# Mean subtraction of the dense rows: three bf16 parts of the mean, turned once per step on TensorE, replacing the fp32 broadcast matmuls

A Trainium2 kernel in raw Bass, reviewed for correctness before it was run.

## The reference

~~~python
import numpy as np
import jax
import jax.numpy as jnp
def _softmax(x, axis=-1):
    return jax.nn.softmax(x, axis=axis)
def _gelu(x):
    return jax.nn.gelu(x, approximate=True)
def _silu(x):
    return jax.nn.silu(x)
def _sigmoid(x):
    return jax.nn.sigmoid(x)
def _layernorm(x, axis=-1, eps=1e-05):
    m = jnp.mean(x, axis=axis, keepdims=True)
    v = jnp.var(x, axis=axis, keepdims=True)
    return (x - m) / jnp.sqrt(v + eps)
def _scatter_add(tgt, idx, src, axis=0):
    return tgt.at[idx].add(src)
def _segment_sum(src, seg, n):
    return jax.ops.segment_sum(src, seg, n)
kernel_name = 'mk_gnn_preln_d1_gnn_r64_00b106'
def setup_inputs(seed: int=0):
    np.random.seed(seed)
    _w = jnp.asarray
    def _rec_inputs():
        import jax
        import jax.numpy as jnp
        _gk = jax.random.key(seed)
        x = -0.0003713 + 1 * jax.random.normal(jax.random.fold_in(_gk, 1), (100000, 128), jnp.float32)
        src = jax.random.randint(jax.random.fold_in(_gk, 2), (25000,), 0, 100000, jnp.int32)
        dst = jnp.minimum((100000 * jax.random.uniform(jax.random.fold_in(_gk, 3), (25000,)) ** 2.0).astype(jnp.int32), 99999)
        _o = jnp.argsort(dst, stable=True)
        src = src[_o]
        dst = dst[_o]
        return (x, src, dst)
    x, src, dst = _rec_inputs()
    def _L0_gnn_setup():
        import jax, jax.numpy as jnp
        import numpy as np
        N = 100000
        E = 15625
        D_IN = 128
        D_OUT = 128
        key = jax.random.key(seed)
        ks = jax.random.split(key, 6)
        ego_embedding = jax.random.normal(ks[0], (N, D_IN), dtype=jnp.float32)
        norm = jax.random.uniform(ks[1], (N, 1), dtype=jnp.float32)
        src = jax.random.randint(ks[2], (E,), 0, N, dtype=jnp.int32)
        dst = jax.random.randint(ks[3], (E,), 0, N, dtype=jnp.int32)
        s = 1.0 / np.sqrt(D_IN)
        W1 = jax.random.uniform(ks[4], (D_IN, D_OUT), dtype=jnp.float32, minval=-s, maxval=s)
        W2 = jax.random.uniform(ks[5], (D_IN, D_OUT), dtype=jnp.float32, minval=-s, maxval=s)
        return {'ego_embedding': ego_embedding, 'norm': norm, 'src': src, 'dst': dst, 'W1': W1, 'W2': W2}
    _L0_gnn_all = _L0_gnn_setup()
    _L0_gnn_in = {k: v for k, v in _L0_gnn_all.items() if k in ('W1', 'W2')}
    del _L0_gnn_all
    return {'x': x, 'src': src, 'dst': dst, 'L0_gnn_W1': _L0_gnn_in['W1'], 'L0_gnn_W2': _L0_gnn_in['W2']}
def reference(x, src, dst, L0_gnn_W1, L0_gnn_W2):
    import jax
    import jax.numpy as jnp
    def _L0_gnn_ref(ego_embedding, norm, src, dst, W1, W2):
        import jax, jax.numpy as jnp
        import numpy as np
        N = 100000
        E = 15625
        D_IN = 128
        D_OUT = 128
        h_src = ego_embedding[src]
        h_dst = ego_embedding[dst]
        msg = h_src @ W1 + h_src * h_dst @ W2
        msg = msg * (norm[src] * norm[dst])
        h_N = jax.ops.segment_sum(msg, dst, num_segments=N)
        h_N = h_N + ego_embedding @ W1
        h = jnp.where(h_N >= 0, h_N, 0.2 * h_N)
        nrm = jnp.sqrt(jnp.sum(h * h, axis=1, keepdims=True))
        h = h / jnp.maximum(nrm, 1e-12)
        return h
    deg = jnp.maximum(jax.ops.segment_sum(jnp.ones(dst.shape, jnp.float32), dst, num_segments=100000), 1.0)
    deg_isqrt = deg ** (-0.5)
    h = jnp.maximum(_layernorm(x, axis=-1), 0.0)
    x = x + _L0_gnn_ref(h, deg_isqrt[:, None], src, dst, L0_gnn_W1, L0_gnn_W2)
    return x
_drawn_inputs = setup_inputs
def setup_inputs(seed=0):
    import zlib
    import numpy as np
    out = dict(_drawn_inputs(seed))
    spreads = {}
    factors = {'L0_gnn_W2': 3.703}
    for name, (base, spread) in spreads.items():
        noise = np.random.default_rng([zlib.crc32(name.encode()), seed]).standard_normal(out[name].shape)
        drawn = base * np.exp(spread * noise) if base else spread * noise
        out[name] = jnp.asarray(drawn.astype(out[name].dtype))
    for name, factor in factors.items():
        out[name] = (out[name] * factor).astype(out[name].dtype)
    return out
~~~

## The kernel before

This version passed the check below.

Parts that the change does not touch are left out, as marked.

~~~python
from contextlib import ExitStack
import numpy as np
import concourse.bass as bass
from concourse import mybir
ALU = mybir.AluOpType
ACT = mybir.ActivationFunctionType
AX = mybir.AxisListType
F32 = mybir.dt.float32
F16 = mybir.dt.float16
BF16 = mybir.dt.bfloat16
I32 = mybir.dt.int32
P = 128
D = 128
EPS = 1e-5
NORM_MIN = 1e-12
SLOPE = 0.2
TD = 16
TE = 4
TS = TD + 2 * TE
NQ = TD // 4
BUFS = 4
XBUFS = 12
UN = 12
class Step:
# ... lines 25 to 28 left out
    def buf(self, d=0, n=BUFS):
        return (self.r + d) % n
    def dma(self, d=0, per=1, n=BUFS):
        return (self.blk * (UN // n) + ((self.r + d) // n + 1)) * (16 * per)
def gnn_preln_kernel(nc, x, src, dst, W1, W2, out):
    N = x.shape[0]
    E = src.shape[0]
    CH = P * TD
    STEPS = -(-N // CH)
    G = STEPS * TE
    assert G * P >= E and D == x.shape[1]
    LASTP = (N - (STEPS - 1) * CH) // TD
    assert (STEPS - 1) * CH + LASTP * TD == N
    Q = G // 2
    QW = 2 * P
    QF = E // QW
    QR = E - QF * QW
    assert QF == Q - 1 and 0 < QR < QW
    RW = G
    RL = E - (P - 1) * RW
    assert 0 < RL <= RW and 2 * RW + TE <= 512
    BEYOND = 1 << 17
    assert N < BEYOND
    PAD = float(1 << 20)
    AHEAD = 5
    LOOPS = (STEPS - 1 - AHEAD) // UN
    srcd = nc.dram_tensor("src_rows", [Q, QW], F32).ap()
    nfd = nc.dram_tensor("same_segment", [Q, QW], BF16).ap()
    GP = G * P
    CW = 4 * P
    padded = nc.dram_tensor("padded_edges", [2, GP], I32).ap()
    sdst = nc.dram_tensor("sorted_dst", [GP + 2, 1], I32).ap()
    ssrc = nc.dram_tensor("sorted_src", [GP + 2, 1], I32).ap()
    flagd = nc.dram_tensor("late_flag", [1, 1], I32).ap()
    lated = nc.dram_tensor("edge_rows", [Q * P, 2 * D], F32).ap()
    with ExitStack() as ctx:
        def sb(name, shape, dt=F32):
            return ctx.enter_context(nc.sbuf_tensor(name, shape, dt))
        def sem(name):
            return ctx.enter_context(nc.semaphore(name))
        def sems(name, n=BUFS):
            return [sem(f"{name}{i}") for i in range(n)]
        ident = sb("ident", [P, P])
        nident = sb("nident", [P, P])
        w1 = sb("w1", [P, D])
        w2 = sb("w2", [P, D])
        eps = sb("eps", [P, 1])
        ones = sb("ones", [1, 1])
        xin = sb("xin", [P, BUFS, TD * D])
        ybuf = sb("ybuf", [P, BUFS, TD * D])
        xo = sb("xo", [P, 2, TD * D])
        ct = sb("ct", [P, 2, 4 * D])
        xs = sb("xs", [P, XBUFS, TE, D])
        xd = sb("xd", [P, XBUFS, TE, D])
        srow = sb("srow", [P, BUFS, TE * P])
        ge = sb("ge", [P, 2, 2, TE * P], F16)
# ... lines 85 to 89 left out
        cnt = sb("cnt", [P, TE])
        deg = sb("deg", [P, TE])
        same = sb("same", [P, BUFS, TE * P], BF16)
        hs = sb("hs", [P, 2, TE, D])
        hd = sb("hd", [P, 2, TE, D])
        hdt = sb("hdt", [P, 2, TE * P])
        agg = sb("agg", [P, 2, TE * P])
        prod = sb("prod", [P, 2, TE * P])
        msg = sb("msg", [P, 2, TE * D])
        ye = sb("ye", [P, BUFS, TE * D])
        oe = sb("oe", [P, BUFS, TE, D])
        bst = sb("bst", [P, 2, TS * 3])
        mean = bst[:, :, 1::3]
        m2 = bst[:, :, 2::3]
        guard = sb("guard", [P, BUFS, TD + TE])
        sd = sb("sd", [P, 2 * TE])
        rs = sb("rs", [P, 2, 2 * TE])
        scs = sb("scs", [P, 2, 2 * TE])
        bia = sb("bia", [P, 2, 2 * TE])
        ss = sb("ss", [P, BUFS, TD + TE])
        d2 = sb("d2", [P, TD + 3 * TE])
        dd = sb("dd", [P, TD + 3 * TE])
        rd = sb("rd", [P, TD + 3 * TE])
        junk = sb("junk", [P, TD + TE, D], BF16)
        cjk = sb("cjk", [P, TE, RW], BF16)
# ... lines 115 to 148 left out
        pt = ctx.enter_context(nc.psum_tensor("pt", [P, 2, 512], F32))
        pu = ctx.enter_context(nc.psum_tensor("pu", [P, 2, 512], F32))
        pe_s = ctx.enter_context(nc.psum_tensor("pe_s", [P, 512], F32))
        pe_d = ctx.enter_context(nc.psum_tensor("pe_d", [P, 512], F32))
        pe_m = ctx.enter_context(nc.psum_tensor("pe_m", [P, 512], F32))
        pe_x = ctx.enter_context(nc.psum_tensor("pe_x", [P, 512], F32))
        turned = [pt[:, 0, :], pt[:, 1, :], pu[:, 0, :], pu[:, 1, :], pe_s[:], pe_d[:], pe_m[:], pe_x[:]]
        s_filled = sem("s_filled")
        s_nat = sem("s_nat")
        s_w = sem("s_w")
        s_zero = sem("s_zero")
        s_ident = sem("s_ident")
        s_iota = sem("s_iota")
        s_const = sem("s_const")
        s_ch = sem("s_ch")
        s_endc = sem("s_endc")
        s_carryrow = sem("s_carryrow")
        s_late = sem("s_late")
        s_ends = sem("s_ends")
        s_carry = sem("s_carry")
        s_firstc = sem("s_firstc")
        s_firsts = sem("s_firsts")
        s_totalrow = sem("s_totalrow")
        s_totals = sem("s_totals")
        s_natf = sem("s_natf")
        s_turn = sem("s_turn")
        s_idx = sem("s_idx")
# ... lines 176 to 209 left out
        sstaged = sem("sstaged")
        bn_done = sem("bn_done")
        edge_bn_done = sem("edge_bn_done")
        sd_ready = sem("sd_ready")
        rs_chain = sem("rs_chain")
        affine_ready = sem("affine_ready")
        relu_done = sem("relu_done")
        et_done = sem("et_done")
        hdt_done = sem("hdt_done")
        scan_done = sem("scan_done")
        prod_done = sem("prod_done")
        em_done = sem("em_done")
        msg_done = sem("msg_done")
        ye_done = sem("ye_done")
        t_done = sem("t_done")
        t_evac = sem("t_evac")
        m_done = sem("m_done")
        u_evac = sem("u_evac")
        y_done = sem("y_done")
        ss_done = sem("ss_done")
        d2_ready = sem("d2_ready")
        dd_ready = sem("dd_ready")
        rd_ready = sem("rd_ready")
        f_done = sem("f_done")
        late_got = sems("late_got", 2)
        late_put = sem("late_put")
        lstaged = sem("lstaged")
        def steps(eng, do, last):
            for i in range(UN):
                do(Step(0, i), i)
            with eng.Fori(1, LOOPS) as blk:
                for r in range(UN):
                    do(Step(blk, r), None)
            for i in range(LOOPS * UN, last + 1):
                do(Step(LOOPS, i - LOOPS * UN), i)
        def has(i, d):
            return i is None or 0 <= i + d < STEPS
        def whole(n):
            return [(0, n // 16 * 16), (n // 16 * 16, n)] if n % 16 else [(0, n)]
        def chunk(t, s, i, d):
            if i is not None and i + d == STEPS - 1:
                return t[(STEPS - 1) * CH:N, :].rearrange("(p t) f -> p (t f)", t=TD), whole(LASTP)
            return t[bass.ds(s(d) * CH, CH), :].rearrange("(p t) f -> p (t f)", t=TD), whole(P)
        def more(i, d):
            return 16 * (len(whole(LASTP)) - 1) if i is not None and i + d == STEPS - 1 else 0
        block = ctx.enter_context(nc.Block())
        @block.sync
        def _(sp):
# ... lines 258 to 316 left out
            for b in range(BUFS):
                n = len(range(b, STEPS, BUFS))
                sp.wait_ge(out_stored[b], 16 * n + (more(STEPS - 1, 0) if b == (STEPS - 1) % BUFS else 0))
                sp.wait_ge(late_stored[b], 16 * n)
        @block.gpsimd
        def _(pool):
            pool.memset(ident[:], 0.0).then_inc(s_zero, 1)
            pool.iota(iotai, pattern=[[1, QW]], base=0, channel_multiplier=0)
            pool.iota(rowi[:, 0:1], pattern=[[0, 1]], base=0, channel_multiplier=1).then_inc(s_iota, 1)
# ... lines 326 to 330 left out
            with pool.If(unsorted > 0):
# ... lines 332 to 347 left out
                def load_chunk(c):
                    pool.dma_start(crowi, padded[0, bass.ds(c * CW, CW)].rearrange("(o w) -> o w", o=1)
                                   .to_broadcast([P, CW])).then_inc(u_row, 16)
                load_chunk(0)
                with pool.Fori(1, GP // CW) as c:
# ... lines 353 to 356 left out
                def stage_group(g, b):
                    pool.tensor_copy(estage[:, b, :], ecol[:, bass.ds(g, 1), :].rearrange("p o c -> p (o c)")
                                     ).then_inc(u_staged, 1)
                def put_group(g, b, first=False, last=False):
                    if not first:
                        pool.wait_ge(u_put, g * 32)
# ... lines 363 to 386 left out
            row_limit = pool.to_reg(N - 1)
            def gather(to, rows, index, limit, done):
                pool.indirect_dma_start(out=to, out_offset=None, in_=rows,
                                        in_offset=bass.IndirectOffsetOnAxis(ap=index, axis=0),
                                        bounds_check=limit, oob_is_err=False).then_inc(done, 16)
            def scatter(rows, index, done):
                pool.indirect_dma_start(out=out, out_offset=bass.IndirectOffsetOnAxis(ap=index, axis=0),
                                        in_=rows, in_offset=None,
                                        bounds_check=row_limit, oob_is_err=False).then_inc(done, 16)
            def stage_gather(s, d):
                pool.tensor_copy(stage[:, s.buf(d, XBUFS), :],
# ... lines 398 to 403 left out
            def gather_rows(s, i, d):
# ... lines 405 to 409 left out
                if has(i, after):
                    used = s.buf(after, XBUFS)
                    pool.wait_ge(xs_got[used], s.dma(after, TE, XBUFS))
                    pool.wait_ge(xd_got[used], s.dma(after, TE, XBUFS))
                pool.wait_ge(staged, s(d + 1))
                if has(i, d + 1):
# ... lines 416 to 424 left out
            def do(s, i):
                if has(i, AHEAD):
                    gather_rows(s, i, AHEAD)
                if has(i, -3):
                    b = s.buf(-3)
                    pool.wait_ge(f_done, s(-2))
                    pool.wait_ge(out_stored[b], s.dma(-3) + more(i, -3))
                    if has(i, -4):
                        pool.wait_ge(out_stored[s.buf(-4)], s.dma(-4))
                    if has(i, -6):
                        pool.wait_ge(scattered[s.buf(-6)], s.dma(-6, TE))
                    pool.wait_ge(sstaged, s(-2))
                    if has(i, -2):
# ... lines 438 to 441 left out
            for b in range(BUFS):
                n = len(range(b, STEPS, BUFS))
                pool.wait_ge(scattered[b], 16 * TE * n)
                pool.wait_ge(out_stored[b], 16 * n + (more(STEPS - 1, 0) if b == (STEPS - 1) % BUFS else 0))
                pool.wait_ge(late_stored[b], 16 * n)
            pool.wait_ge(s_flag, 16)
            late = pool.value_load(flagd, min_val=0, max_val=1)
            with pool.If(late > 0):
                def bring(q, b):
                    pool.tensor_copy(lstage[:, b, :], idl[:, bass.ds(q, 1), :].rearrange("p o h -> p (o h)")
                                     ).then_inc(lstaged, 1)
                    pool.dma_start(lrow[:, b, :], lated[bass.ds(q * P, P), :]).then_inc(late_got[b], 16)
                def put(q, b, times, first=False, last=False):
                    pool.wait_ge(late_got[b], times * 16 + 16)
                    if not first:
# ... lines 457 to 464 left out
                with pool.Fori(0, Q // 2 - 1) as half:
                    put(half * 2 + 1, 1, half)
                    put(half * 2 + 2, 0, half + 1)
                put(Q - 1, 1, Q // 2 - 1, last=True)
                pool.wait_ge(late_put, 32 * Q)
            pool.nop()
        @block.vector
        def _(dve):
# ... lines 473 to 481 left out
            dve.memset(nat[:, 3, :], 0).then_inc(s_filled, 1)
            dve.memset(eps[:], EPS)
            dve.memset(ones[:], 1.0)
            dve.memset(rows, 0.0)
            dve.memset(onesq, 1.0)
            dve.memset(guard[:], NORM_MIN * NORM_MIN)
            dve.memset(d2[:], 1.0)
            dve.wait_ge(s_iota, 1)
            dve.tensor_scalar(ioq, iotai[0:Q, :], 1.0, None, ALU.add)
            chain(dve.tensor_scalar(rowi[:, 1:2], rowi[:, 0:1], 1, None, ALU.logical_shift_right))
            dve.tensor_scalar(lim[:], rowi[:, 1:2], float(CH), float(CH - 1), ALU.mult, ALU.add)
            dve.wait_ge(s_ident, 1)
            dve.tensor_scalar(nident[:], ident[:], -1.0, None, ALU.mult).then_inc(s_const, 1)
            dve.wait_ge(s_nat, 16 * (6 + 3 * len(whole(QF))))
            dve.scalar_tensor_tensor(flf, nat[:, 1, :], 0.0, nat[:, 0, :], ALU.add, ALU.is_gt, accum_out=ucol[:]
                                     ).then_inc(s_unsorted, 1)
            def local(chain):
                dve.tensor_copy(natf[:, 0, :], nat[:, 3, :])
                chain(dve.tensor_copy(df, nat[:, 0, :]))
                dve.tensor_scalar(natf[:, 1, :], df, float(N - 1), None, ALU.min)
                chain(dve.tensor_tensor(nf, nat[:, 0, :], nat[:, 1, :], ALU.is_equal))
                dve.tensor_tensor(nl, nat[:, 0, :], nat[:, 2, :], ALU.is_equal)
                dve.tensor_copy(nf16[:], nf)
                chain(dve.tensor_tensor_scan(cloc, nf, onesq, 0.0, ALU.mult, ALU.add))
                dve.tensor_copy(endc[:, 0:1], cloc[:, QW - 1:QW])
                dve.tensor_copy(endc[:, 2:3], nf[:, 0:1])
                dve.scalar_tensor_tensor(endc[:, 1:2], cloc[:, QW - 1:QW], float(QW), nf[:, 0:1],
                                         ALU.is_equal, ALU.mult)
                chain(dve.tensor_tensor(fsm, cloc, ioq, ALU.is_equal))
                chain(dve.tensor_scalar(flf, df, lim[:, 0:1], None, ALU.is_gt))
                chain(dve.tensor_tensor(natf[:, 7, :], flf, nl, ALU.max))
                chain(dve.scalar_tensor_tensor(natf[:, 3, :], natf[:, 7, :], PAD, df, ALU.mult, ALU.add))
                chain(dve.tensor_scalar(natf[:, 7, :], flf, -1.0, 1.0, ALU.mult, ALU.add))
                chain(dve.tensor_tensor(flf, natf[:, 7, :], nl, ALU.max))
                chain(dve.scalar_tensor_tensor(natf[:, 4, :], flf, PAD, df, ALU.mult, ALU.add))
                chain(dve.tensor_scalar(flf, natf[:, 4, :], float(N), None, ALU.is_lt))
                chain(dve.tensor_reduce(endc[:, 4:5], flf, AX.X, ALU.max))
            dve.wait_ge(s_unsorted, 1)
            local(chain)
# ... lines 521 to 525 left out
            with dve.If(unsorted > 0):
# ... lines 527 to 545 left out
                with dve.Fori(0, GP // CW) as c:
# ... lines 547 to 555 left out
                    for k in range(4):
                        dve.wait_ge(u_ch, c * each + (before + 1 + G + k))
                        dve.scalar_tensor_tensor(cjunk, crowf, dcf[:, bass.ds(c * 4 + k, 1)], masks[:, k, :],
                                                 ALU.is_equal, ALU.mult, accum_out=tie[:, k:k + 1]).then_inc(u_ch, 1)
                    dve.wait_ge(u_ch, c * each + (before + 1 + G + 4))
                    dve.tensor_tensor(rank, rank, cacc, ALU.add).then_inc(u_ch, 1)
                    dve.wait_ge(u_ch, c * each + (before + 2 + G + 4))
                    dve.tensor_tensor(rank[:, bass.ds(c * 4, 4)], rank[:, bass.ds(c * 4, 4)], tie, ALU.add
                                      ).then_inc(u_ch, 1)
                dve.wait_ge(u_ch, GP // CW * each + before)
                dve.tensor_scalar(ecol[:, :, 0], rank, 1.0, None, ALU.add).then_inc(u_rank, 1)
                dve.wait_ge(u_rank, 1)
                dve.wait_ge(u_back, 96)
# ... lines 569 to 581 left out
            chain(dve.tensor_tensor_scan(rows[0:1, 3, 0:Q], rows[0:1, 1, 0:Q], rows[0:1, 0, 0:Q], 0.0,
                                         ALU.mult, ALU.add))
            dve.tensor_tensor(rows[0:1, 4, 1:Q], rows[0:1, 2, 1:Q], rows[0:1, 3, 0:Q - 1], ALU.mult).then_inc(s_carryrow, 1)
            dve.wait_ge(s_carry, 1)
            chain(dve.tensor_copy(flr[:], pe_d[0:Q, 0:1]))
# ... lines 587 to 597 left out
            dve.tensor_tensor_scan(rows[0:1, 8, Q - 1::-1], rows[0:1, 7, Q - 1::-1], rows[0:1, 6, Q - 1::-1], 0.0,
                                   ALU.mult, ALU.add).then_inc(s_totalrow, 1)
            dve.wait_ge(s_totals, 1)
            chain(dve.tensor_copy(flr[:], pe_d[0:Q, 0:1]))
# ... lines 602 to 619 left out
            dve.tensor_scalar(ftab[:, 0, :], fdp[:, 0, :], 32.0, None, ALU.mult)
            dve.tensor_scalar(ftab[:, 1, :], fdp[:, 1, :], 0.25, None, ALU.mult).then_inc(s_ftab, 1)
            ndf = nd[:].rearrange("p q h -> p (q h)")
            s4f = s4[:].rearrange("p q h -> p (q h)")
            def row_masks(s, d, i=None):
                h = s.buf(d, 2)
                dve.wait_ge(srow_loaded[s.buf(d)], s.dma(d))
                if i is None or i + d >= 2:
                    dve.wait_ge(lk_done, s(d - 1) * 2)
# ... lines 629 to 659 left out
            def row_pair(s, d, at, rows):
                return dve.bn_stats(bst[:, s.buf(d, 2), at * 3:(at + 2) * 3], rows)
            def stats_dense(s, d, first, last, i=None):
                b = s.buf(d)
                if first == 0:
                    dve.wait_ge(x_loaded[b], s.dma(d) + more(i, d))
                for t in range(first, last, 2):
                    if t == TD // 2:
                        dve.wait_ge(x_loaded2[b], s.dma(d) + more(i, d))
                    pair = row_pair(s, d, t, xin[:, b, t * D:(t + 2) * D].rearrange("p (r f) -> p f r", r=2))
                if last == TD:
                    pair.then_inc(bn_done, 1)
            def stats_edges(s, d, k):
                e = s.buf(d, XBUFS)
                at = k % 2 * 2
                if k == 0:
                    dve.wait_ge(xs_got[e], s.dma(d, TE, XBUFS))
                if k == 2:
                    dve.wait_ge(xd_got[e], s.dma(d, TE, XBUFS))
                rows_in = (xs, xd)[k // 2]
                pair = row_pair(s, d, TD + 2 * k, rows_in[:, e, at:at + 2, :].rearrange("p r f -> p f r"))
                if k == 3:
                    pair.then_inc(edge_bn_done, 1)
            def stats_guard(s, d):
                dve.wait_ge(bn_done, s(d + 1))
                dve.tensor_scalar(guard[:, s.buf(d), 0:TD], m2[:, s.buf(d, 2), 0:TD], NORM_MIN * NORM_MIN / D,
                                  EPS * NORM_MIN * NORM_MIN, ALU.mult, ALU.add)
            def out_edges(s, first, last):
                b, e = s.buf(-2), s.buf(-2, XBUFS)
                for t in range(first, last):
                    dve.scalar_tensor_tensor(oe[:, b, t, :], ye[:, b, t * D:(t + 1) * D], rd[:, TD + t:TD + t + 1],
                                             xd[:, e, t, :], ALU.mult, ALU.add)
            def out_dense(s, first, last):
                b = s.buf(-2)
                for t in range(first, last):
                    f = slice(t * D, (t + 1) * D)
                    row = dve.scalar_tensor_tensor(xo[:, s.buf(-2, 2), f], ybuf[:, b, f], rd[:, t:t + 1],
                                                   xin[:, b, f], ALU.mult, ALU.add)
                if last == TD:
                    row.then_inc(f_done, 1)
            def leaky_quarter(s, q):
                yq = ybuf[:, s.buf(-1), q * 512:(q + 1) * 512]
                done = dve.scalar_tensor_tensor(yq, yq, SLOPE, yq, ALU.mult, ALU.max)
                if q == 3:
                    done.then_inc(y_done, 1)
            stats_dense(Step(0, 0), 0, 0, TD, 0)
            for k in range(4):
                stats_edges(Step(0, 0), 0, k)
            stats_guard(Step(0, 0), 0)
            def do(s, i):
                if has(i, -1):
                    b, h, hp = s.buf(-1), s.buf(-1, 2), s.buf(-2, 2)
                    dve.wait_ge(et_done, s())
                    dve.wait_ge(same_loaded[b], s.dma(-1))
                    if has(i, -3):
                        dve.wait_ge(em_done, s(-2))
                    if i == 1:
                        start = 0.0
                    else:
                        dve.wait_ge(scan_done, s(-1))
                        start = agg[:, hp, TE * P - 1:TE * P]
                    dve.tensor_tensor_scan(agg[:, h, :], same[:, b, :], pe_s[:], start, ALU.mult, ALU.add
                                           ).then_inc(scan_done, 1)
                if has(i, 0):
# ... lines 724 to 728 left out
                if has(i, -1):
                    hh = s.buf(-1, 2)
                    dve.wait_ge(scan_done, s())
                    dve.wait_ge(hdt_done, s())
                    dve.tensor_tensor(prod[:, hh, :], agg[:, hh, :], hdt[:, hh, :], ALU.mult).then_inc(prod_done, 1)
                if has(i, 0):
                    dve.wait_ge(rs_chain, s() * 2 + 1)
                    dve.wait_ge(rd_ready, s(1))
                    dve.tensor_tensor(scs[:, h, :], rs[:, h, :], rd[:, TD + TE:TD + 3 * TE], ALU.mult).then_inc(rs_chain, 1)
                    dve.wait_ge(rs_chain, s() * 2 + 2)
                    dve.scalar_tensor_tensor(bia[:, h, :], mean[:, h, TD:TS], -1.0, scs[:, h, :], ALU.mult, ALU.mult
                                             ).then_inc(affine_ready, 1)
                if has(i, -1):
                    dve.wait_ge(u_evac, s() * NQ)
                    leaky_quarter(s, 0)
                if has(i, 2):
                    count_one(s, 2, 0, 0)
                if has(i, -1):
                    leaky_quarter(s, 1)
                if has(i, 2):
                    count_one(s, 2, 0, 1)
                if has(i, -2):
                    dve.wait_ge(ss_done, s(-1))
                    dve.tensor_tensor(d2[:, 0:TD + TE], ss[:, s.buf(-2), :], guard[:, s.buf(-2), :], ALU.max
                                      ).then_inc(d2_ready, 1)
                if has(i, 1):
                    if has(i, -1):
                        dve.wait_ge(t_done, s() * NQ)
                    stats_dense(s, 1, 0, 4, i)
                if has(i, -1):
                    leaky_quarter(s, 2)
                if has(i, 1):
                    stats_dense(s, 1, 4, 8, i)
                if has(i, -1):
                    leaky_quarter(s, 3)
                if has(i, 1):
                    stats_dense(s, 1, 8, TD, i)
                dve.wait_ge(dd_ready, s(2))
                dve.reciprocal(rd[:], dd[:]).then_inc(rd_ready, 1)
                if has(i, 1):
                    stats_guard(s, 1)
                if has(i, -2):
                    dve.wait_ge(rd_ready, s(2))
                    if has(i, -6):
                        dve.wait_ge(scattered[s.buf(-2)], s.dma(-6, TE))
                        dve.wait_ge(late_stored[s.buf(-2)], s.dma(-6))
                    if has(i, -4):
                        dve.wait_ge(out_stored[s.buf(-4)], s.dma(-4))
                for k in range(4):
                    if has(i, -2):
                        if k < 2:
                            out_edges(s, k * 2, k * 2 + 2)
                        else:
                            out_dense(s, k * 2 - 4, k * 2 - 2)
                    if has(i, 1):
                        stats_edges(s, 1, k)
                for k in range(2):
                    if has(i, -2):
                        out_dense(s, 4 + 3 * k, 7 + 3 * k)
                    if has(i, 2):
                        count_one(s, 2, 1, k)
                if has(i, -2):
                    out_dense(s, 10, 13)
                if has(i, 2):
                    degrees(s, 2)
                if has(i, -2):
                    out_dense(s, 13, TD)
                if has(i, 3):
                    row_masks(s, 3)
                if has(i, -1):
                    mb = msg[:, s.buf(-1, 2), :]
                    dve.wait_ge(msg_done, s())
                    dve.scalar_tensor_tensor(ye[:, s.buf(-1), :], mb, SLOPE, mb, ALU.mult, ALU.max
                                             ).then_inc(ye_done, 1)
            steps(dve, do, STEPS + 1)
        @block.scalar
        def _(act):
            act.wait_ge(dg_done, 1)
            act.activation(dd[:], d2[:], ACT.Sqrt).then_inc(dd_ready, 1)
            def do(s, i):
                def relu_quarter(q):
                    act.wait_ge(t_done, s() * NQ + (q + 1))
                    if q >= 2 or has(i, -1):
                        act.wait_ge(m_done, s() * NQ + (q - 1))
                    act.activation(ct[:, q % 2, :], pt[:, q % 2, :], ACT.Relu).then_inc(t_evac, 1)
                def copy_quarter(q):
                    act.wait_ge(m_done, s() * NQ + (q + 1))
                    act.copy(ybuf[:, s.buf(), q * 512:(q + 1) * 512], pu[:, q % 2, :]).then_inc(u_evac, 1)
                def relu_rows(to, rows, scale, bias):
                    for t in range(TE):
                        last = act.activation(to[:, t, :], rows[:, t, :], ACT.Relu, bias=bias[:, t:t + 1],
                                              scale=scale[:, t:t + 1])
                    return last
# ... lines 822 to 832 left out
                if has(i, -1):
                    act.wait_ge(et_done, s())
                    if has(i, -3):
                        act.wait_ge(em_done, s(-2))
                        act.wait_ge(prod_done, s(-2))
                    act.copy(hdt[:, s.buf(-1, 2), :], pe_d[:]).then_inc(hdt_done, 1)
                if has(i, 0):
                    relu_quarter(0)
# ... lines 841 to 874 left out
                if has(i, -1):
                    act.wait_ge(em_done, s())
                    if has(i, -3):
                        act.wait_ge(ye_done, s(-2))
                    act.copy(msg[:, s.buf(-1, 2), :], pe_m[:]).then_inc(msg_done, 1)
                    act.wait_ge(y_done, s())
                    squares(-1, 0, 3)
                if has(i, 0):
                    copy_quarter(2)
                if has(i, -1):
                    squares(-1, 3, 5)
                if has(i, 0):
                    copy_quarter(3)
                if has(i, -1):
                    squares(-1, 5, 10)
            steps(act, do, STEPS + 1)
        @block.tensor
        def _(pe):
            pe.wait_ge(s_const, 1)
            pe.wait_ge(s_unsorted, 1)
            pe.matmul(pe_x[0:1, 0:Q], ucol[:, 0:1], ident[0:Q, 0:Q], start=True, stop=True).then_inc(s_urow, 1)
            pe.wait_ge(s_endc, 1)
            for a, row in enumerate((0, 1, 3, 4)):
                for h in range(2):
                    last = pe.transpose(turned[a][:, h * P:h * P + Q], natf[:, row, h * P:(h + 1) * P], ident[0:Q, 0:Q])
            last.then_inc(s_turn, 1)
            for k, c in enumerate((0, 1, 2, 4)):
                last = pe.matmul(pe_s[0:1, k * P:k * P + Q], endc[:, c:c + 1], ident[0:Q, 0:Q], start=True, stop=True)
            last.then_inc(s_ends, 1)
            pe.wait_ge(s_carryrow, 1)
            pe.matmul(pe_d[0:Q, 0:1], rows[0:1, 4, 0:Q], ones[0:1, 0:1], start=True, stop=True).then_inc(s_carry, 1)
            pe.wait_ge(s_firstc, 1)
            for k in range(2):
                last = pe.matmul(pe_s[0:1, k * P:k * P + Q], endc[:, 5 + k:6 + k], ident[0:Q, 0:Q], start=True, stop=True)
            last.then_inc(s_firsts, 1)
            pe.wait_ge(s_totalrow, 1)
            pe.matmul(pe_d[0:Q, 0:1], rows[0:1, 8, 1:Q + 1], ones[0:1, 0:1], start=True, stop=True).then_inc(s_totals, 1)
            pe.wait_ge(s_natf, 1)
            for h in range(2):
                last = pe.transpose(turned[4][:, h * P:h * P + Q], natf[:, 7, h * P:(h + 1) * P], ident[0:Q, 0:Q])
            last.then_inc(s_turn, 1)
            pe.wait_ge(s_idx, 2)
            pe.wait_ge(s_ftab, 1)
            pe.wait_ge(s_w, 32)
            def lookup(s, d, half, i=None):
# ... lines 920 to 927 left out
                    edges = slice((half * 2 + k) * P, (half * 2 + k + 1) * P)
                    for part in range(2):
                        last = pe.matmul(pe_x[:, k * RW:(k + 1) * RW], ge[:, h, 0, edges], ftab[:, part, :],
                                         start=part == 0, stop=part == 1)
                if half:
                    for k in range(TE):
                        last = pe.matmul(pe_x[:, 2 * RW + k:2 * RW + k + 1], ge[:, h, 1, k * P:(k + 1) * P], fcar[:],
                                         start=True, stop=True)
                last.then_inc(lk_done, 1)
            for d in range(2):
                for half in range(2):
                    lookup(Step(0, 0), d, half, 0)
            def do(s, i):
                def turn_quarter(q):
                    if q >= 2 or has(i, -1):
                        pe.wait_ge(t_evac, s() * NQ + (q - 1))
                    for t in range(4):
                        f = slice(t * D, (t + 1) * D)
                        col = q * 4 + t
                        pe.matmul(pt[:, q % 2, f], xin[:, s.buf(), col * D:(col + 1) * D], ident[:],
                                  is_transpose=True, start=True, stop=False)
                        last = pe.matmul(pt[:, q % 2, f], mean[:, s.buf(0, 2), col:col + 1].to_broadcast([P, D]),
                                         nident[:], start=False, stop=True)
                    last.then_inc(t_done, 1)
                def mul_quarter(q):
                    pe.wait_ge(t_evac, s() * NQ + (q + 1))
                    if q >= 2 or has(i, -1):
                        pe.wait_ge(u_evac, s() * NQ + (q - 1))
                    for t in range(4):
                        f = slice(t * D, (t + 1) * D)
                        last = pe.matmul(pu[:, q % 2, f], ct[:, q % 2, f], w1[:], start=True, stop=True)
                    last.then_inc(m_done, 1)
                if has(i, 0):
                    pe.wait_ge(bn_done, s(1))
                    turn_quarter(0)
                    turn_quarter(1)
                    mul_quarter(0)
                if has(i, 2):
                    lookup(s, 2, 0)
                if has(i, 0):
                    turn_quarter(2)
                    mul_quarter(1)
                    turn_quarter(3)
                if has(i, -1):
                    h = s.buf(-1, 2)
                    pe.wait_ge(hdt_done, s())
                    pe.wait_ge(prod_done, s())
                    if has(i, -2):
                        pe.wait_ge(msg_done, s(-1))
                    for t in range(TE):
                        f = slice(t * D, (t + 1) * D)
                        pe.matmul(pe_m[:, f], hdt[:, h, f], w1[:], start=True, stop=False)
                        pe.matmul(pe_m[:, f], agg[:, h, f], w1[:], start=False, stop=False)
                        last = pe.matmul(pe_m[:, f], prod[:, h, f], w2[:], start=False, stop=True)
                    last.then_inc(em_done, 1)
                if has(i, 2):
                    lookup(s, 2, 1)
                if has(i, 0):
                    mul_quarter(2)
                    mul_quarter(3)
                    h = s.buf(0, 2)
                    pe.wait_ge(relu_done, s(1))
                    if has(i, -1):
                        pe.wait_ge(scan_done, s())
                        pe.wait_ge(hdt_done, s())
                    for t in range(TE):
                        f = slice(t * D, (t + 1) * D)
                        pe.transpose(pe_s[:, f], hs[:, h, t, :], ident[:])
                        last = pe.transpose(pe_d[:, f], hd[:, h, t, :], ident[:])
                    last.then_inc(et_done, 1)
            steps(pe, do, STEPS)
def kernel(**inputs):
    import concourse.bacc as bacc
    from concourse.bass_utils import run_bass_kernel_spmd
    nc = bacc.Bacc("TRN2", target_bir_lowering=False, num_devices=1)
    arrays, args = {}, []
    for name in ("x", "src", "dst", "L0_gnn_W1", "L0_gnn_W2"):
        a = np.ascontiguousarray(inputs[name])
        arrays[f"in_{name}"] = a
        args.append(nc.dram_tensor(f"in_{name}", a.shape, mybir.dt.from_np(a.dtype), kind="ExternalInput").ap())
    out = nc.dram_tensor("out", arrays["in_x"].shape, F32, kind="ExternalOutput").ap()
# ... lines 1009 to 1012 left out
~~~

## The change

Each transposed 128×128 block of x still needs its row means subtracted in PSUM, and the old kernel did that with a full fp32 matmul against a negated identity. The new version splits each fp32 mean exactly into three bf16 parts, kept in place in the `bst` words whose counts and second moments are no longer needed. One bf16 matmul per step turns all 48 part columns into rows, ScalarE copies them to `mt`, and each block then subtracts its mean with a cheap bf16 matmul whose stationary operand `pickb` selects three rows with −1. The means of step i+1 are turned at the end of trip i, so the turn stays off the critical path.

~~~diff
--- before.py
+++ after.py
@@ -68,9 +68,12 @@
             return ctx.enter_context(nc.semaphore(name))
         def sems(name, n=BUFS):
             return [sem(f"{name}{i}") for i in range(n)]
         ident = sb("ident", [P, P])
-        nident = sb("nident", [P, P])
+        identb = sb("identb", [P, P], BF16)
+        pick = sb("pick", [3 * TD, TD])
+        pickb = sb("pickb", [3 * TD, TD], BF16)
+        mt = sb("mt", [3 * TD, P], BF16)
         w1 = sb("w1", [P, D])
         w2 = sb("w2", [P, D])
         eps = sb("eps", [P, 1])
         ones = sb("ones", [1, 1])
@@ -98,8 +101,10 @@
         msg = sb("msg", [P, 2, TE * D])
         ye = sb("ye", [P, BUFS, TE * D])
         oe = sb("oe", [P, BUFS, TE, D])
         bst = sb("bst", [P, 2, TS * 3])
+        parts = [bst[:, h, 0:TD * 3].bitcast(BF16)[:, 1::2] for h in range(2)]
+        upper = bst[:, :, 0:TD * 3].rearrange("p b (t w) -> p b w t", w=3)
         mean = bst[:, :, 1::3]
         m2 = bst[:, :, 2::3]
         guard = sb("guard", [P, BUFS, TD + TE])
         sd = sb("sd", [P, 2 * TE])
@@ -159,8 +164,9 @@
         s_zero = sem("s_zero")
         s_ident = sem("s_ident")
         s_iota = sem("s_iota")
         s_const = sem("s_const")
+        s_pick = sem("s_pick")
         s_ch = sem("s_ch")
         s_endc = sem("s_endc")
         s_carryrow = sem("s_carryrow")
         s_late = sem("s_late")
@@ -220,8 +226,12 @@
         prod_done = sem("prod_done")
         em_done = sem("em_done")
         msg_done = sem("msg_done")
         ye_done = sem("ye_done")
+        rest_done = sem("rest_done")
+        parts_done = sem("parts_done")
+        mt_done = sem("mt_done")
+        mt_evac = sem("mt_evac")
         t_done = sem("t_done")
         t_evac = sem("t_evac")
         m_done = sem("m_done")
         u_evac = sem("u_evac")
@@ -490,9 +500,10 @@
             dve.tensor_scalar(ioq, iotai[0:Q, :], 1.0, None, ALU.add)
             chain(dve.tensor_scalar(rowi[:, 1:2], rowi[:, 0:1], 1, None, ALU.logical_shift_right))
             dve.tensor_scalar(lim[:], rowi[:, 1:2], float(CH), float(CH - 1), ALU.mult, ALU.add)
             dve.wait_ge(s_ident, 1)
-            dve.tensor_scalar(nident[:], ident[:], -1.0, None, ALU.mult).then_inc(s_const, 1)
+            thirds = ident[0:3 * TD, 0:3 * TD].rearrange("p (t w) -> p t w", w=3)
+            dve.tensor_reduce(pick[:], thirds, AX.X, ALU.add, negate=True).then_inc(s_const, 1)
             dve.wait_ge(s_nat, 16 * (6 + 3 * len(whole(QF))))
             dve.scalar_tensor_tensor(flf, nat[:, 1, :], 0.0, nat[:, 0, :], ALU.add, ALU.is_gt, accum_out=ucol[:]
                                      ).then_inc(s_unsorted, 1)
             def local(chain):
@@ -683,8 +694,16 @@
             def stats_guard(s, d):
                 dve.wait_ge(bn_done, s(d + 1))
                 dve.tensor_scalar(guard[:, s.buf(d), 0:TD], m2[:, s.buf(d, 2), 0:TD], NORM_MIN * NORM_MIN / D,
                                   EPS * NORM_MIN * NORM_MIN, ALU.mult, ALU.add)
+            def mean_rest(s, d, k):
+                b = s.buf(d, 2)
+                dve.wait_ge(bn_done, s(d + 1))
+                if k:
+                    dve.wait_ge(rest_done, s(d + 1))
+                word, to = ((mean[:, b, 0:TD], upper[:, b, 0, :]), (upper[:, b, 0, :], upper[:, b, 2, :]))[k]
+                high = bst[:, b, 0:TD * 3].bitcast(BF16)[:, (3 if k == 0 else 1)::6]
+                dve.tensor_tensor(to, word, high, ALU.subtract).then_inc((rest_done, parts_done)[k], 1)
             def out_edges(s, first, last):
                 b, e = s.buf(-2), s.buf(-2, XBUFS)
                 for t in range(first, last):
                     dve.scalar_tensor_tensor(oe[:, b, t, :], ye[:, b, t * D:(t + 1) * D], rd[:, TD + t:TD + t + 1],
@@ -704,9 +723,11 @@
                     done.then_inc(y_done, 1)
             stats_dense(Step(0, 0), 0, 0, TD, 0)
             for k in range(4):
                 stats_edges(Step(0, 0), 0, k)
+            mean_rest(Step(0, 0), 0, 0)
             stats_guard(Step(0, 0), 0)
+            mean_rest(Step(0, 0), 0, 1)
             def do(s, i):
                 if has(i, -1):
                     b, h, hp = s.buf(-1), s.buf(-1, 2), s.buf(-2, 2)
                     dve.wait_ge(et_done, s())
@@ -752,9 +773,9 @@
                     dve.tensor_tensor(d2[:, 0:TD + TE], ss[:, s.buf(-2), :], guard[:, s.buf(-2), :], ALU.max
                                       ).then_inc(d2_ready, 1)
                 if has(i, 1):
                     if has(i, -1):
-                        dve.wait_ge(t_done, s() * NQ)
+                        dve.wait_ge(mt_done, s())
                     stats_dense(s, 1, 0, 4, i)
                 if has(i, -1):
                     leaky_quarter(s, 2)
                 if has(i, 1):
@@ -765,8 +786,9 @@
                     stats_dense(s, 1, 8, TD, i)
                 dve.wait_ge(dd_ready, s(2))
                 dve.reciprocal(rd[:], dd[:]).then_inc(rd_ready, 1)
                 if has(i, 1):
+                    mean_rest(s, 1, 0)
                     stats_guard(s, 1)
                 if has(i, -2):
                     dve.wait_ge(rd_ready, s(2))
                     if has(i, -6):
@@ -781,8 +803,10 @@
                         else:
                             out_dense(s, k * 2 - 4, k * 2 - 2)
                     if has(i, 1):
                         stats_edges(s, 1, k)
+                        if k == 0:
+                            mean_rest(s, 1, 1)
                 for k in range(2):
                     if has(i, -2):
                         out_dense(s, 4 + 3 * k, 7 + 3 * k)
                     if has(i, 2):
@@ -802,10 +826,17 @@
                                              ).then_inc(ye_done, 1)
             steps(dve, do, STEPS + 1)
         @block.scalar
         def _(act):
+            act.wait_ge(s_const, 1)
+            act.copy(identb[:], ident[:])
+            act.copy(pickb[:], pick[:]).then_inc(s_pick, 1)
+            def copy_means(s, d):
+                act.wait_ge(mt_done, s(d + 1))
+                act.copy(mt[:], pe_m[0:3 * TD, 0:P]).then_inc(mt_evac, 1)
             act.wait_ge(dg_done, 1)
             act.activation(dd[:], d2[:], ACT.Sqrt).then_inc(dd_ready, 1)
+            copy_means(Step(0, 0), 0)
             def do(s, i):
                 def relu_quarter(q):
                     act.wait_ge(t_done, s() * NQ + (q + 1))
                     if q >= 2 or has(i, -1):
@@ -884,8 +915,10 @@
                 if has(i, -1):
                     squares(-1, 3, 5)
                 if has(i, 0):
                     copy_quarter(3)
+                if has(i, 1):
+                    copy_means(s, 1)
                 if has(i, -1):
                     squares(-1, 5, 10)
             steps(act, do, STEPS + 1)
         @block.tensor
@@ -936,8 +969,13 @@
                 last.then_inc(lk_done, 1)
             for d in range(2):
                 for half in range(2):
                     lookup(Step(0, 0), d, half, 0)
+            def turn_means(s, d):
+                pe.wait_ge(parts_done, s(d + 1))
+                pe.matmul(pe_m[0:3 * TD, 0:P], parts[s.buf(d, 2)], identb[:], start=True, stop=True).then_inc(mt_done, 1)
+            pe.wait_ge(s_pick, 1)
+            turn_means(Step(0, 0), 0)
             def do(s, i):
                 def turn_quarter(q):
                     if q >= 2 or has(i, -1):
                         pe.wait_ge(t_evac, s() * NQ + (q - 1))
@@ -945,10 +983,11 @@
                         f = slice(t * D, (t + 1) * D)
                         col = q * 4 + t
                         pe.matmul(pt[:, q % 2, f], xin[:, s.buf(), col * D:(col + 1) * D], ident[:],
                                   is_transpose=True, start=True, stop=False)
-                        last = pe.matmul(pt[:, q % 2, f], mean[:, s.buf(0, 2), col:col + 1].to_broadcast([P, D]),
-                                         nident[:], start=False, stop=True)
+                        if q == 0 and t == 0:
+                            pe.wait_ge(mt_evac, s(1))
+                        last = pe.matmul(pt[:, q % 2, f], pickb[:, col:col + 1].to_broadcast([3 * TD, P]), mt[:], start=False, stop=True)
                     last.then_inc(t_done, 1)
                 def mul_quarter(q):
                     pe.wait_ge(t_evac, s() * NQ + (q + 1))
                     if q >= 2 or has(i, -1):
@@ -957,9 +996,10 @@
                         f = slice(t * D, (t + 1) * D)
                         last = pe.matmul(pu[:, q % 2, f], ct[:, q % 2, f], w1[:], start=True, stop=True)
                     last.then_inc(m_done, 1)
                 if has(i, 0):
-                    pe.wait_ge(bn_done, s(1))
+                    pe.wait_ge(x_loaded[s.buf()], s.dma() + more(i, 0))
+                    pe.wait_ge(x_loaded2[s.buf()], s.dma() + more(i, 0))
                     turn_quarter(0)
                     turn_quarter(1)
                     mul_quarter(0)
                 if has(i, 2):
@@ -984,8 +1024,13 @@
                     lookup(s, 2, 1)
                 if has(i, 0):
                     mul_quarter(2)
                     mul_quarter(3)
+                if has(i, 1):
+                    if has(i, -1):
+                        pe.wait_ge(msg_done, s())
+                    turn_means(s, 1)
+                if has(i, 0):
                     h = s.buf(0, 2)
                     pe.wait_ge(relu_done, s(1))
                     if has(i, -1):
                         pe.wait_ge(scan_done, s())
~~~

## The check

The check is the build for the chip, then a run in the instruction-level simulator with its race detector on. The run must end, and the outputs must be finite and agree with the reference within bounds. The ways it can end:

A. it passes
B. a data race: two accesses to the same memory (SBUF, PSUM or DRAM) that nothing orders, a PSUM bank conflict among them
C. a semaphore race: a wait that different increments can meet, or an increment or clear that is not ordered with a wait and can change what the wait sees
D. deadlock or hang: instructions wait on each other for ever, whether the build finds the cycle, the simulator stops, or the run times out
E. NaN or inf turns up in an output or on the way
F. wrong values: finite, but they differ from the reference by more than the check allows
G. a read of memory that was never written or still holds another tile's data, or an access out of bounds
H. the build refuses the kernel: no space, an operand or instruction that the hardware rules do not allow, or a check of the builder such as low-precision accumulation
I. the chip stops the program with an error

## The review, before the run

**Layout and numerics.** Word 3t+1 of `bst` is the mean. `[:, 3::6]` is its high half and `[:, 1::6]` is the high half of word 3t; each gives 16 elements out of 96. Truncation leaves at most 16 bits, then 8, so both subtractions are exact. The three parts sum to the fp32 mean. `parts` (`[:, 1::2]`) has 48 columns in 3t+w order. `pick[k, t]` is −1 where k//3 = t, which matches. Copying `pe_m` to bf16 `mt` loses nothing.

The last step loads 106 partitions. The other 22 hold finite rows of an earlier step, as before, so no NaN enters the sum.

**`bst`, PE read against DVE rewrite.** At trip i, `stats_dense(s, 1, …)` rewrites the half last used by step i−1. `dve.wait_ge(mt_done, s())` asks for i increments, and the i-th is step i−1's turn. PE no longer reads `mean` in `turn_quarter`, so dropping the `t_done` wait is sound. Edge words 48–71 are disjoint from the parts.

**`mt`, one buffer.** `copy_means(s, 1)` at trip i waits `mt_done` ≥ i+2. That increment comes from the `turn_means` placed after all four `turn_quarter` calls of trip i, so every reader is done. PE waits `mt_evac` ≥ i+1 before its first read.

**`pe_m`, now shared.** `turn_means` at trip i follows the msg copy through `pe.wait_ge(msg_done, s())`; trip 0 has no message. The edge matmuls of trip i+1 follow `mt_evac` ≥ i+2, waited in `turn_quarter(0)`. The last turn is at trip STEPS−2, and its copy is waited on at STEPS−1. The `start=True` of `turn_means` clears the bank's bits, and no accumulation group is open there at that time.

**Lost ordering.** PE no longer waits `bn_done` ≥ i+1. It has already waited `parts_done` ≥ i+1 in the previous trip (or the prologue), and that increment comes later on DVE. The waits on `x_loaded` and `x_loaded2` use the counts DVE uses, including `more(i, 0)` = 16 at the last step. The next load into that slot needs `f_done` of the same step, so it cannot satisfy them early.

**Deadlock.** The new chain in trip i is `mean_rest(…, 1)` on DVE, then `turn_means`, then `copy_means`. DVE needs `dd_ready` ≥ i+2 and `u_evac` ≥ 4i before that point. The visible ACT code puts `copy_means` after `copy_quarter(3)`, with the omitted ACT body earlier. `lookup(s, 2, 1)`, the edge matmuls and the msg copy also come first. In the prologue ACT issues its first Sqrt before `copy_means`. No cycle found.

**Setup.** `s_const` follows `s_ident` on DVE, so ACT may read both `ident` and `pick`. `s_pick` sits on the second ACT copy and covers `identb` by in-order completion, the pattern `relu_rows` already relies on.

**Least trusted place.** `stats_guard` reads `m2`, and `mean_rest(…, 1)` overwrites those words on the same engine. `rest_done` comes from the instruction before the guard, so no semaphore covers that read, and in the prologue the two are adjacent. The Trainium skill page "VectorE: DVE Perf Modes" warns of same-engine read-after-write. This is write-after-read on an in-order queue, where the read starts first. A detector that ignores program order would flag it. The separate slots of `junk` and `cjk` hint at strictness over repeated writes, which leaves real doubt.

**Build.** SBUF grows by 608 − 512 = 96 bytes per partition. The visible tensors come to roughly 198 KiB against the roughly 208 KiB usable that the skill page "SBUF — State Buffer" gives, and some allocations are not shown. The F32-to-BF16 `bitcast` and `negate=True` look ordinary. Mixed fp32/bf16 DVE inputs already occur in the scan. K=48 and M=48 start at partition 0, and both matmul operands are bf16. Five more semaphores look affordable.

Chances: A 66%, B 16%, C 1%, D 3%, E 1%, F 3%, G 2%, H 7%, I 1%.

Forecast: A

## The result

The version failed with a data race.

~~~text
RaceCondition: Single-core race (core 0)
WRITE(bst) without proper synchronization with prior op READ(bst) which is DVE instruction #113, but this WRITE is only synchronized with DVE instructions through #112.
Prior Instruction I-2416 : DVE TensorScalarPtr wait:S[bn_done]>=1 out=[dt.float32@guard_set:[[80, 128], [1, 16]]] in=[dt.float32@bst_set+2:[[144, 128], [3, 16]], 0.0000000000000000000000000078125, 0.000000000000000000000000000010000000000000001] op0=AluOpType.mult reverse0=False op1=AluOpType.add reverse1=False apply_transpose=False is_tensor_scalar_addr=False is_scalar_tensor_tensor=False is_tensor_tensor_scan=False negate_second_output=False 
Current Instruction I-2419 : DVE TensorTensor wait:S[rest_done]>=1 out=[dt.float32@bst_set+2:[[144, 128], [3, 16]]] in=[dt.float32@bst_set:[[144, 128], [3, 16]], dt.bfloat16@bst_set+1:[[288, 128], [6, 16]]] op=AluOpType.subtract  update:S[parts_done]++1
~~~

## The repair

A later version passed the same check. Against the failing version:

~~~diff
--- before.py
+++ after.py
@@ -718,21 +718,21 @@
                     row.then_inc(f_done, 1)
             def leaky_quarter(s, q):
                 yq = ybuf[:, s.buf(-1), q * 512:(q + 1) * 512]
                 done = dve.scalar_tensor_tensor(yq, yq, SLOPE, yq, ALU.mult, ALU.max)
                 if q == 3:
                     done.then_inc(y_done, 1)
             stats_dense(Step(0, 0), 0, 0, TD, 0)
             for k in range(4):
                 stats_edges(Step(0, 0), 0, k)
-            mean_rest(Step(0, 0), 0, 0)
             stats_guard(Step(0, 0), 0)
-            mean_rest(Step(0, 0), 0, 1)
+            for k in range(2):
+                mean_rest(Step(0, 0), 0, k)
             def do(s, i):
                 if has(i, -1):
                     b, h, hp = s.buf(-1), s.buf(-1, 2), s.buf(-2, 2)
                     dve.wait_ge(et_done, s())
                     dve.wait_ge(same_loaded[b], s.dma(-1))
                     if has(i, -3):
                         dve.wait_ge(em_done, s(-2))
                     if i == 1:
                         start = 0.0
@@ -781,20 +781,20 @@
                 if has(i, 1):
                     stats_dense(s, 1, 4, 8, i)
                 if has(i, -1):
                     leaky_quarter(s, 3)
                 if has(i, 1):
                     stats_dense(s, 1, 8, TD, i)
                 dve.wait_ge(dd_ready, s(2))
                 dve.reciprocal(rd[:], dd[:]).then_inc(rd_ready, 1)
                 if has(i, 1):
+                    stats_guard(s, 1)
                     mean_rest(s, 1, 0)
-                    stats_guard(s, 1)
                 if has(i, -2):
                     dve.wait_ge(rd_ready, s(2))
                     if has(i, -6):
                         dve.wait_ge(scattered[s.buf(-2)], s.dma(-6, TE))
                         dve.wait_ge(late_stored[s.buf(-2)], s.dma(-6))
                     if has(i, -4):
                         dve.wait_ge(out_stored[s.buf(-4)], s.dma(-4))
                 for k in range(4):
                     if has(i, -2):
~~~

## Which parts matter

Each of these was run through the same check:

- only the part of the repair at lines 727 to 729 (from `mean_rest(Step(0, 0), 0, 0)`) of the failing version: failed with a data race, as before
- only the part of the repair at lines 790 to 791 (from `mean_rest(s, 1, 0)`) of the failing version: failed with a data race, as before

## Why

**The two instructions.** The tool's prior instruction is the `tensor_scalar` in `stats_guard`. It reads `m2[:, s.buf(d, 2), 0:TD]`, which the message prints as `bst_set+2` with step 3 and count 16. The current instruction is `mean_rest` with k = 1. It writes `upper[:, b, 2, :]`, which the message prints as the same `bst_set+2`, step 3, count 16. The read must finish before the write replaces those words.

**What orders them.** The wait of the writer is `dve.wait_ge(rest_done, s(d + 1))`. Only `mean_rest` with k = 0 increments `rest_done`. The failing prologue issues, in this order:

1. `mean_rest(Step(0, 0), 0, 0)`, which makes `rest_done` 1.
2. `stats_guard(Step(0, 0), 0)`, which reads `m2` and increments nothing.
3. `mean_rest(Step(0, 0), 0, 1)`, which waits `rest_done` ≥ 1 and writes the words of `m2`.

The increment belongs to the instruction before the guard. By the message, the wait covers DVE "through #112", and the guard is "#113". The other wait, `bn_done` ≥ 1, is met by a still earlier `bn_stats`. Both instructions run on DVE, but the detector does not take program order as proof that the read has finished.

**The same order inside a trip.** `do` issues `mean_rest(s, 1, 0)`, then `stats_guard(s, 1)`, and later `mean_rest(s, 1, 1)` after `stats_edges(s, 1, 0)`. In trip 0 the last of these waits `rest_done` ≥ 2, and the second increment comes from that trip's `mean_rest(s, 1, 0)`, again before the guard. Where `has(i, -2)` holds, `dve.wait_ge(rd_ready, s(2))` lies between, but the `reciprocal` that meets it also precedes the guard. The waits on `scattered`, `late_stored`, `out_stored` and `xs_got` concern DMAs that do not depend on this guard.

**The repair.** It moves `stats_guard` ahead of `mean_rest` with k = 0 at both places. The guard reads word 2 of each triple, and k = 0 writes word 0, so these two may run in either order. The `rest_done` increment now comes from an instruction after the guard. The existing wait therefore covers the guard as well as the k = 0 result. This supplies a semaphore order for the pair rather than hiding it from the check, and it adds no wait and no instruction.

**Which lines matter.** Both moves are needed. With only lines 727 to 729 or only lines 790 to 791 repaired, the kernel still failed with a data race. Writing the two prologue calls as `for k in range(2)` is only another form of the same calls. The rest of the change (`pickb`, `mt`, `turn_means`, `copy_means`, the new waits on `x_loaded`) stays as it was in the version that passed.

**Not settled.** The full messages of the two partial runs are not printed. That each fails at the site it leaves unrepaired is inferred from the code.

## On a chip

Harm on a chip is unlikely, though none of the runs shown was on one: the read stands ahead of the write in the Vector queue, which the PSUM skill page calls strict FIFO, and the stale data that the VectorE page measures is for a read after a write, not for a write after a read. By the code, an overtaken read would only alter `guard`, which enters as a floor of about 1e-24 times the row variance in a `max` with `ss`, so ordinary rows would not change.

## The review in hindsight

The review found the exact pair and its cause: "`rest_done` comes from the instruction before the guard, so no semaphore covers that read". It then chose A with 16% on B.

The step that went wrong is the weighing. "This is write-after-read on an in-order queue, where the read starts first." is a statement about the chip, not about the detector. The review's next sentence, "A detector that ignores program order would flag it", names what happened, yet A kept 66%. Nothing in the code as printed shows that the detector accepts issue order between two instructions of VectorE.

The code points the other way. `stats_guard` waits on `bn_done` and `mean_rest` waits on `rest_done`, both DVE waiting on DVE, so order within the engine is built with semaphores there. Those waits guard reads after writes and do not prove the rule for a write after a read. They do show that program order is not simply relied on, and the check runs a race detector.

The review's sentence on `rest_done` fits both places, but it names only the prologue, "in the prologue the two are adjacent". The trips hold the same uncovered pair, since no wait between the guard and `mean_rest(s, 1, 1)` is met by a DVE instruction after the guard. The reordering that closes the gap adds no wait, so nothing in the data flow required the failing order.

## What to carry to other kernels

When a change reuses words of a buffer in place, list every earlier reader of those words, those on the same engine included, and find the semaphore wait or explicit drain that covers each one. Of the instructions of the engine that increments, a wait by itself covers at most those up to the one whose increment meets it, so a reader issued after that instruction is not covered by that wait even when it precedes the writer in the queue. On an engine that completes in order, putting the reader before the incrementing instruction, where the data flow allows it, can close the gap without a further wait, and every copy of the sequence, prologue and loop body alike, has to be checked.
